# A change to a kernel

A Trainium2 kernel in Tile for eight cores. Each change is traced through the code before it is run; then its result is given, and at the end why.

## The inputs

From the reference program:

~~~python
kernel_name = 'mk_conv_preact_d1_conv_nchw8_9882b9'
_drawn_inputs = setup_float32
def setup_float32(seed: int = 0):
    np.random.seed(seed)
    _w = jnp.asarray
    def _rec_inputs():
        import jax
        import jax.numpy as jnp
        _gk = jax.random.key(0)
        x = -0.000125 + 0.9999 * jax.random.normal(jax.random.fold_in(_gk, 1), (32, 8, 256, 512), jnp.float32)
        return x
    x = _rec_inputs()
    def _L0_conv_setup():
        import jax, jax.numpy as jnp
        import numpy as np
        T, B, N, D = (32, 8, 256, 512)
        TAU = 2.0
        VTH = 1.0
        ALPHA = 4.0
        def _spike(v):
            s = jax.nn.sigmoid(ALPHA * v)
            return s + jax.lax.stop_gradient((v > 0).astype(v.dtype) - s)
        key = jax.random.key(0)
        k0, k1, k2 = jax.random.split(key, 3)
        scale = 1.0 / np.sqrt(D)
        return {'x': jax.random.normal(k0, (T, B, N, D), jnp.float32), 'tr_mx': jnp.zeros((B, N, D), jnp.float32), 'W_lif': jax.random.normal(k1, (D, D), jnp.float32) * scale, 'b_lif': jnp.zeros((D,), jnp.float32), 'W_rec': jax.random.normal(k2, (D, D), jnp.float32) * scale, 'b_rec': jnp.zeros((D,), jnp.float32)}
    _L0_conv_all = _L0_conv_setup()
    _L0_conv_in = {k: v for k, v in _L0_conv_all.items() if k in ('tr_mx', 'W_lif', 'b_lif', 'W_rec', 'b_rec', )}
    del _L0_conv_all
    return {
        "x": x,
        "L0_conv_tr_mx": _L0_conv_in["tr_mx"],
        "L0_conv_W_lif": _L0_conv_in["W_lif"],
        "L0_conv_b_lif": _L0_conv_in["b_lif"],
        "L0_conv_W_rec": _L0_conv_in["W_rec"],
        "L0_conv_b_rec": _L0_conv_in["b_rec"],
    }
def setup_float32(seed=0):
    import zlib
    import numpy as np
    out = dict(_drawn_inputs(seed))
    spreads = {'L0_conv_tr_mx': (0.0, 0.587), 'L0_conv_b_lif': (0.0, 0.1), 'L0_conv_b_rec': (0.0, 0.1)}
    factors = {}
    for name, (base, spread) in spreads.items():
        noise = np.random.default_rng([zlib.crc32(name.encode()), seed]).standard_normal(out[name].shape)
        drawn = base * np.exp(spread * noise) if base else spread * noise
        out[name] = jnp.asarray(drawn.astype(out[name].dtype))
    for name, factor in factors.items():
        out[name] = (out[name] * factor).astype(out[name].dtype)
    return out
def setup_inputs():
    return {k: jnp.asarray(v).astype(jnp.bfloat16) for k, v in setup_float32(0).items()}
~~~

## The kernel

This version passes the check below.

~~~python
import ml_dtypes
import numpy as np
from concourse import bass, mybir
from concourse.libnrt import (
    PhysicalAddress,
    get_dma_mask_from_physical,
    logical_to_physical_core_id,
)
A = mybir.AluOpType
AF = mybir.ActivationFunctionType
ET = mybir.EngineType
BF = mybir.dt.bfloat16
F32 = mybir.dt.float32
T, B, N, D = 32, 8, 256, 512
NARM = 256
RING = 5
BATCHES = [1, 1, 1, 1, 2, 2, 4, 4, 8, 8]
LOCAL = 4
def input_shard_spec():
    return {
        "x": (None, ("core_a", "core_b"), None, None),
        "L0_conv_tr_mx": (("core_a", "core_b", "hbm"), None, None),
    }
def _consts():
    c = np.zeros((128, 40), np.float32)
    c[:, 0:32] = 2.0 ** np.arange(32)[None, :]
    c[:, 32] = 1.0
    c[65, 33] = -1.0
    return c
def _constb():
    c = np.zeros((128, 384), np.float32)
    c[:, 0:128] = np.eye(128)
    c[:, [128 + 64, 128 + 65, 128 + 96]] = -1.0
    c[:, [256 + 0, 256 + 32]] = 1.0
    return c.astype(ml_dtypes.bfloat16)
def _sel():
    s = np.zeros((8, 8, 128), np.float32)
    for r in range(8):
        s[r, 2 * (r // 2) : 2 * (r // 2) + 2, :] = 1.0 / (2 * N * D)
    return s.reshape(64, 128)
def kernel(tc, ins, outs):
    nc = tc.nc
    x, out = ins["x"], outs[0]
    consts = nc.inline_tensor(_consts(), name="gn_consts")
    constb = nc.inline_tensor(_constb(), name="gn_constb")
    seld = nc.inline_tensor(_sel(), name="gn_sel")
    pid = nc.sync.partition_id()
    own = pid % 2
    batch_of, starts = {}, []
    t0 = 0
    for j, n in enumerate(BATCHES):
        starts.append(t0)
        for t in range(t0, t0 + n):
            batch_of[t] = j
        t0 += n
    with (
        tc.tile_pool(name="const", bufs=1) as cp,
        tc.tile_pool(name="work", bufs=2) as wp,
        tc.tile_pool(name="pst", bufs=1, space=bass.MemoryType.PSUM) as pst,
        tc.tile_pool(name="ps1", bufs=2, space=bass.MemoryType.PSUM) as ps1,
        tc.tile_pool(name="ps2", bufs=2, space=bass.MemoryType.PSUM) as ps2,
        tc.tile_pool(name="pss", bufs=1, space=bass.MemoryType.PSUM) as pss,
    ):
        ring = [cp.tile([128, 8, 2 * D], BF, name=f"ring{i}") for i in range(RING)]
        recvs = {j: cp.tile([8, 2 * n], F32, name=f"recv{j}") for j, n in enumerate(BATCHES) if starts[j] >= LOCAL}
        xs, xo = {}, {}
        cst = cp.tile([128, 40], F32, name="cst")
        onesn = cp.tile([128, 128], F32, name="onesn")
        half = cp.tile([128, 32], F32, name="half")
        cbf = cp.tile([128, 384], BF, name="cbf")
        sel = cp.tile([8, 128], F32, name="sel")
        wl = cp.tile([128, 4, D], BF, name="wl")
        wr = cp.tile([128, 4, D], BF, name="wr")
        bl = cp.tile([1, D], BF, name="bl")
        br = cp.tile([128, 2, D], BF, name="br")
        lst = cp.tile([128, D], BF, name="lst")
        warm = cp.tile([128, 512], BF, name="warm")
        ident = cbf[:, 0:128]
        def load_x(t):
            src = x[t, bass.ds(own, 1)].rearrange("o (p q) d -> p (o q d)", q=2)
            xs[t] = cp.tile([128, 2 * D], BF, name=f"x{t}", )
            nc.sync.dma_start(out=xs[t][:], in_=src)
        def load_other(t):
            src = x[t, bass.ds(1 - own, 1)].rearrange("o (p q) d -> p (o q d)", q=2)
            xo[t] = wp.tile([128, 2 * D], BF, name=f"xo{t}", tag="xo", bufs=4)
            nc.sync.dma_start(out=xo[t][:], in_=src)
        with (
            tc.collective(
                replica_groups=[list(range(8))],
                shared_outs=[r[:] for r in ring] + [r[:] for r in recvs.values()],
                sems=len(BATCHES) + 2 * RING + 1,
            ) as cc,
            tc.manual_schedule(),
        ):
            st_sems = cc.sems[: len(BATCHES)]
            arr_sems = cc.sems[len(BATCHES) : len(BATCHES) + RING]
            credits = cc.sems[len(BATCHES) + RING : len(BATCHES) + 2 * RING]
            told = cc.sems[-1]
            parts = {}
            negm, rstd, rs2, R = {}, {}, {}, {}
            def part(j, o=""):
                if (j, o) not in parts:
                    parts[j, o] = cp.tile([128, 2 * BATCHES[j]], F32, name=f"part{o}{j}")
                return parts[j, o]
            def add_up(t, src, o="", on_dve=False):
                j = batch_of[t]
                i = t - starts[j]
                p = part(j, o)[:, i : i + 1]
                if on_dve:
                    jd = wp.tile([128, 2 * D], BF, name="jd", bufs=1)
                    nc.vector.tensor_scalar(jd[:], src[:], 1.0, 0.0, op0=A.mult, op1=A.add, accum_out=p)
                else:
                    ja = wp.tile([128, 2 * D], BF, name="ja", bufs=1)
                    nc.scalar.activation(ja[:], src[:], AF.Identity, accum_out=p)
            def square_up(t, src, o=""):
                j = batch_of[t]
                n, i = BATCHES[j], t - starts[j]
                ja = wp.tile([128, 2 * D], BF, name="ja", bufs=1)
                nc.scalar.activation(ja[:], src[:], AF.Square, accum_out=part(j, o)[:, n + i : n + i + 1])
            def stats_send(j):
                n = BATCHES[j]
                loc = pss.tile([1, 2 * n], F32, name="loc", tag="st")
                nc.tensor.matmul(loc[:], cst[:, 32:33], part(j)[:], start=True, stop=True)
                mine = cp.tile([1, 2 * n], F32, name=f"mine{j}")
                nc.scalar.copy(mine[:], loc[:])
                inc = cc.remote_dma_broadcast_einops(
                    recvs[j][:], mine[:], remote_sem=st_sems[j], repeat="R p f -> S (R p) f"
                )
                cc.wait_inc(st_sems[j], inc, acquire=[recvs[j][:]])
            def stats_finish(j):
                n, s0 = BATCHES[j], starts[j]
                tot = pss.tile([128, 2 * n], F32, name="tot", tag="st")
                if s0 < LOCAL:
                    nc.tensor.matmul(tot[:], onesn[:], part(j)[:], start=True, stop=False)
                    nc.tensor.matmul(tot[:], onesn[:], part(j, "o")[:], start=False, stop=True)
                else:
                    nc.tensor.matmul(tot[:], sel[:], recvs[j][:], start=True, stop=True)
                ms = cp.tile([128, 2 * n], F32, name=f"ms{j}")
                m, e2 = ms[:, 0:n], ms[:, n : 2 * n]
                nm = cp.tile([128, n], F32, name=f"nm{j}")
                ve = cp.tile([128, n], F32, name=f"ve{j}")
                rd = cp.tile([128, n], F32, name=f"rd{j}")
                r2 = cp.tile([128, n], F32, name=f"r2{j}")
                sd = cp.tile([128, n], F32, name=f"sd{j}")
                rr = cp.tile([128, n], BF, name=f"rr{j}")
                for i in range(n):
                    t = s0 + i
                    negm[t] = nm[:, i : i + 1]
                    rstd[t] = rd[:, i : i + 1]
                    rs2[t] = r2[:, i : i + 1]
                    R[t] = rr[:, i : i + 1]
                nc.vector.tensor_copy(ms[:], tot[:])
                yield
                nc.vector.scalar_tensor_tensor(ve[:], m, -1.0, m, op0=A.mult, op1=A.mult)
                nc.vector.tensor_scalar(nm[:], m, -1.0, None, op0=A.mult)
                yield
                nc.vector.tensor_tensor(ve[:], ve[:], e2, op=A.add)
                nc.vector.tensor_copy(rr[64:128, :], ms[64:128, 0:n])
                yield
                nc.vector.tensor_scalar(ve[:], ve[:], 0.0, 1e-5, op0=A.max, op1=A.add)
                nc.vector.tensor_tensor(rr[96:128, :], ms[96:128, 0:n], rr[96:128, :], op=A.subtract)
                nc.gpsimd.tensor_tensor(rd[:], ve[:], half[:, 0:n], op=A.pow)
                yield
                nc.vector.tensor_tensor(sd[:], ve[:], rd[:], op=A.mult)
                nc.vector.tensor_tensor(r2[:], rd[:], cst[:, s0 : s0 + n], op=A.mult)
                yield
                nc.vector.tensor_copy(rr[0:64, :], sd[0:64, :])
                yield
                nc.vector.tensor_tensor(rr[32:64, :], sd[32:64, :], rr[32:64, :], op=A.subtract)
            pending = []
            def small(k=1):
                for _ in range(k):
                    while pending:
                        try:
                            next(pending[0])
                            break
                        except StopIteration:
                            pending.pop(0)
            xT, xm, p1, g = {}, {}, {}, {}
            state = {}
            def transposed(src):
                pt = pst.tile([128, 4, 256], BF, name="pt")
                for k in range(4):
                    for q in range(2):
                        nc.tensor.transpose(
                            pt[:, k, q * 128 : (q + 1) * 128], src[:, q * D + k * 128 : q * D + (k + 1) * 128], ident
                        )
                return pt
            def first(t):
                pt = transposed(xs[t])
                xT[t] = wp.tile([128, 4, 256], BF, name="xT", bufs=3)
                if t == 0:
                    nc.vector.tensor_scalar(
                        xT[t][:], pt[:], 1.0, 0.0, op0=A.mult, op1=A.add, accum_out=part(0)[:, 0:1]
                    )
                elif t < LOCAL:
                    nc.scalar.activation(xT[t][:], pt[:], AF.Identity, accum_out=part(batch_of[t])[:, 0:1])
                else:
                    nc.scalar.activation(xT[t][:], pt[:], AF.Copy)
            def center(t):
                xm[t] = wp.tile([128, 4, 256], BF, name="xm")
                nc.scalar.activation(xm[t][:], xT[t][:], AF.Identity, bias=negm[t])
            def shifted(t):
                nc.gpsimd.tensor_tensor(xs[t][:], xs[t][:], br[:].rearrange("p q d -> p (q d)"), op=A.add)
            def product_raw(t):
                p1[t] = ps1.tile([128, 4, 256], F32, name="p1")
                for e in range(4):
                    for k in range(4):
                        nc.tensor.matmul(
                            p1[t][:, e, :],
                            wl[:, k, e * 128 : (e + 1) * 128],
                            xT[t][:, k, :],
                            start=(k == 0 and e % 2 == 0),
                            stop=False,
                        )
            def product_bias(t):
                for e in range(4):
                    nc.tensor.matmul(
                        p1[t][:, e, :],
                        lst[:, e * 128 : (e + 1) * 128],
                        R[t].broadcast_to([128, 256]),
                        start=False,
                        stop=(e % 2 == 1),
                    )
            def charge(t):
                Y = wp.tile([128, 4, 256], F32, name="Y", bufs=1)
                nc.vector.scalar_tensor_tensor(Y[:], p1[t][:], rs2[t], state["u"][:], op0=A.mult, op1=A.add)
                state["Y"] = Y
            def gate(t):
                g[t] = wp.tile([128, 4, 256], BF, name="g")
                nc.vector.scalar_tensor_tensor(
                    g[t][:], state["Y"][:], float(2.0 ** (t + 1)), xm[t][:], op0=A.is_le, op1=A.mult
                )
            def reset(t):
                u = wp.tile([128, 4, 256], F32, name="u")
                nc.vector.scalar_tensor_tensor(
                    u[:], state["Y"][:], float(2.0 ** (t + 1)), state["Y"][:], op0=A.is_le, op1=A.mult
                )
                state["u"] = u
            p2s = {}
            def second(t):
                for q in range(2):
                    p2 = ps2.tile([128, D], F32, name="p2")
                    for k in range(4):
                        nc.tensor.matmul(
                            p2[:], g[t][:, k, q * 128 : (q + 1) * 128], wr[:, k, :], start=(k == 0), stop=(k == 3)
                        )
                    p2s[t, q] = p2
            def final(t, q):
                nc.vector.scalar_tensor_tensor(
                    ring[t % RING][:, 0, q * D : (q + 1) * D],
                    p2s.pop((t, q))[:],
                    rstd[t],
                    xs[t][:, q * D : (q + 1) * D],
                    op0=A.mult,
                    op1=A.add,
                )
            def phys(lg, r, par):
                return PhysicalAddress.from_phys(logical_to_physical_core_id(lg - lg % 8 + r, par, trn_type="TRN2"))
            def engines_for(me, peers):
                masks = {i: get_dma_mask_from_physical(me.phys, peers[i].phys) for i in range(1, 8)}
                engs = {}
                for i in sorted(masks, key=lambda i: bin(masks[i]).count("1")):
                    engs[i] = next(e for e in range(16) if masks[i] >> e & 1 and e not in engs.values())
                return engs
            def ship(t):
                s, nxt = t % RING, (t + 1) % RING
                slot = ring[s]
                for arm in tc.SwitchCoreId([ET.Pool], n=NARM):
                    lg, par = arm.logical, arm.node_id_4 & 1
                    r = lg % 8
                    peers = [phys(lg, i, par) for i in range(8)]
                    if r != 0:
                        mask = get_dma_mask_from_physical(arm.pa.phys, peers[0].phys)
                        if t >= RING:
                            cc.wait_inc(credits[s], 1, block_collective=True)
                        cc.remote_dma(
                            slot[:, r, :],
                            slot[:, 0, :],
                            remote_sem=arr_sems[s],
                            pid=peers[0].pnc,
                            routing_id=peers[0].rid,
                            dma_engine_mask=mask,
                        )
                    else:
                        if t == 0:
                            cc.wait_entry_barrier(synchronizes=[slot[:]])
                        if RING <= t + 1 < T:
                            engs = engines_for(arm.pa, peers)
                            cc.remote_sem_update(
                                credits[nxt],
                                pid=peers[1].pnc,
                                routing_id=peers[1].rid,
                                dma_engine_mask=1 << engs[1],
                                release=[ring[nxt][:]],
                                local_sem=told,
                            )
                            cc.remote_dma_fused(
                                [
                                    bass.RemoteDMATransfer(
                                        dma_engine_mask=1 << engs[i],
                                        srcs=[],
                                        dsts=[
                                            bass.Dst(None, rid=peers[i].rid, pnc=peers[i].pnc, write_sem=credits[nxt].sem)
                                        ],
                                        alu_op=bass.HOSTGEN_ALU_COPY,
                                    )
                                    for i in range(2, 8)
                                ],
                                local_sem=told,
                            )
                        if t == T - 1:
                            cc.wait_inc(told, 7 * (T - RING), block_collective=True)
                        tot = sum(bin(get_dma_mask_from_physical(p.phys, peers[0].phys)).count("1") for p in peers[1:])
                        cc.wait_inc(arr_sems[s], tot, acquire=[slot[:]])
            def store(t):
                with tc.If(pid == 0):
                    nc.sync.dma_start(out=out[t].rearrange("b (p q) d -> p b (q d)", q=2), in_=ring[t % RING][:])
            nc.vector.memset(warm[:], 0.0)
            nc.vector.memset(onesn[:], 1.0 / (2 * N * D))
            nc.vector.memset(half[:], -0.5)
            mem = cp.tile([128, 2 * D], BF, name="mem")
            nc.scalar.dma_start(out=cbf[:], in_=constb[:, :])
            nc.scalar.dma_start(out=wl[:], in_=ins["L0_conv_W_lif"][:, :].rearrange("(k p) e -> p k e", p=128))
            nc.scalar.dma_start(out=bl[:], in_=ins["L0_conv_b_lif"][:].rearrange("(o d) -> o d", o=1))
            nc.scalar.activation(warm[:, 0:8], warm[:, 0:8], AF.Square)
            load_x(0)
            load_other(0)
            nc.gpsimd.dma_start(out=cst[:], in_=consts[:, :])
            load_x(1)
            load_other(1)
            nc.sync.dma_start(out=mem[:], in_=ins["L0_conv_tr_mx"][0].rearrange("(p q) d -> p (q d)", q=2))
            load_x(2)
            load_other(2)
            nc.sync.dma_start(out=wr[:], in_=ins["L0_conv_W_rec"][:, :].rearrange("(k p) e -> p k e", p=128))
            nc.gpsimd.dma_start(
                out=br[:],
                in_=ins["L0_conv_b_rec"][:].rearrange("(o q d) -> o q d", o=1, q=1).broadcast_to([128, 2, D]),
            )
            nc.sync.dma_start(out=sel[:], in_=seld[bass.ds(pid * 8, 8), :])
            load_x(3)
            load_other(3)
            for t in range(4, T):
                load_x(t)
            wps = ps2.tile([128, D], F32, name="p2")
            for i in range(8):
                nc.tensor.matmul(wps[:], warm[:, 0:128], warm[:], start=True, stop=True)
            first(0)
            square_up(0, xs[0])
            add_up(0, xo[0], "o", True)
            square_up(0, xo[0], "o")
            rows = ps2.tile([128, D], F32, name="p2")
            for k in range(4):
                nc.tensor.matmul(rows[:], cbf[:, 128:256], wl[:, k, :], start=(k == 0), stop=False)
            nc.tensor.matmul(rows[:], cbf[0:1, 256:384], bl[:], start=False, stop=True)
            rowh = wp.tile([128, D], BF, name="rowh", bufs=1)
            nc.scalar.copy(rowh[:], rows[:])
            nc.vector.scalar_tensor_tensor(lst[:], rowh[:], cst[:, 33:34], rows[:], op0=A.mult, op1=A.add)
            product_raw(0)
            fin = stats_finish(0)
            for _ in fin:
                pass
            memt = transposed(mem)
            u0 = wp.tile([128, 4, 256], F32, name="u")
            nc.scalar.activation(u0[:], memt[:], AF.Copy)
            state["u"] = u0
            center(0)
            product_bias(0)
            shifted(0)
            add_up(1, xo[1], "o", True)
            first(1)
            square_up(1, xs[1])
            square_up(1, xo[1], "o")
            done = LOCAL
            def ahead(k):
                nonlocal done
                for _ in range(k):
                    if done < T:
                        add_up(done, xs[done])
                        square_up(done, xs[done])
                        done += 1
                        if done == T or batch_of[done] != batch_of[done - 1]:
                            stats_send(batch_of[done - 1])
            def ship_out(t):
                ship(t)
                store(t)
            for t in range(T):
                late = t < LOCAL
                charge(t)
                if late:
                    product_raw(t + 1)
                    first(t + 2)
                    if t + 2 < LOCAL:
                        square_up(t + 2, xs[t + 2])
                        square_up(t + 2, xo[t + 2], "o")
                    if t > 0:
                        final(t - 1, 1)
                        ship_out(t - 1)
                    gate(t)
                    if starts[batch_of[t + 1]] == t + 1:
                        pending.append(stats_finish(batch_of[t + 1]))
                        small()
                    second(t)
                    reset(t)
                    small()
                    if t + 2 < LOCAL:
                        add_up(t + 2, xo[t + 2], "o", True)
                    small(2)
                    final(t, 0)
                    small(9)
                    product_bias(t + 1)
                    center(t + 1)
                    shifted(t + 1)
                    ahead(1 if t < 2 else 2)
                    continue
                if t + 2 < T:
                    j = batch_of[t + 2]
                    if starts[j] == t + 2:
                        pending.append(stats_finish(j))
                        small()
                    first(t + 2)
                if t > 0:
                    final(t - 1, 1)
                    ship_out(t - 1)
                small()
                gate(t)
                small()
                if t + 1 < T:
                    center(t + 1)
                    shifted(t + 1)
                    product_raw(t + 1)
                    product_bias(t + 1)
                second(t)
                reset(t)
                small()
                final(t, 0)
                small(9)
                ahead(2 if t % 2 else 1)
            final(T - 1, 1)
            ship_out(T - 1)
~~~

## The check

Each version is built for the chip and then run in the instruction-level simulator with its race detector on. The run must end, and the outputs must be finite and agree with the reference within bounds. A version can fail by a data race, a semaphore race, a deadlock, NaN or inf, wrong values, a read of memory that it has not written, or a refusal by the build. The simulator fills memory that was never written with NaN and refuses most reads of bytes that still belong to an earlier tile. Tile gives a tile its slot at its first write; tiles of one tag take their slots in the order in which the code first writes them, while other ready work may be reordered; a deadlock over slots is found when the kernel is built.

## Change 1, to the kernel above

~~~diff
--- before.py
+++ after.py
@@ -14,8 +14,10 @@
 T, B, N, D = 32, 8, 256, 512
 NARM = 256
 RING = 5
-BATCHES = [1, 1, 1, 1, 2, 2, 4, 4, 8, 8]
+EARLY = 12
+BATCHES = [1, 1, 1, 1, 2, 2, 2, 2, 4, 8, 8]
 LOCAL = 4
+SUMMED = 6
 def input_shard_spec():
     return {
         "x": (None, ("core_a", "core_b"), None, None),
@@ -76,9 +78,11 @@
         lst = cp.tile([128, D], BF, name="lst")
         warm = cp.tile([128, 512], BF, name="warm")
         ident = cbf[:, 0:128]
-        def load_x(t):
+        def load_x(t, paced=False):
             src = x[t, bass.ds(own, 1)].rearrange("o (p q) d -> p (o q d)", q=2)
-            xs[t] = cp.tile([128, 2 * D], BF, name=f"x{t}", )
+            xs[t] = cp.tile([128, 2 * D], BF, name=f"x{t}")
+            if paced:
+                nc.gpsimd.memset(xs[t][0:1, 0:2], 0.0)
             nc.sync.dma_start(out=xs[t][:], in_=src)
         def load_other(t):
             src = x[t, bass.ds(1 - own, 1)].rearrange("o (p q) d -> p (o q d)", q=2)
@@ -188,13 +192,16 @@
                 return pt
             def first(t):
                 pt = transposed(xs[t])
-                xT[t] = wp.tile([128, 4, 256], BF, name="xT", bufs=3)
+                xT[t] = wp.tile([128, 4, 256], BF, name="xT", bufs=5)
                 if t == 0:
                     nc.vector.tensor_scalar(
                         xT[t][:], pt[:], 1.0, 0.0, op0=A.mult, op1=A.add, accum_out=part(0)[:, 0:1]
                     )
-                elif t < LOCAL:
-                    nc.scalar.activation(xT[t][:], pt[:], AF.Identity, accum_out=part(batch_of[t])[:, 0:1])
+                elif t < SUMMED:
+                    i = t - starts[batch_of[t]]
+                    nc.scalar.activation(
+                        xT[t][:], pt[:], AF.Identity, accum_out=part(batch_of[t])[:, i : i + 1]
+                    )
                 else:
                     nc.scalar.activation(xT[t][:], pt[:], AF.Copy)
             def center(t):
@@ -202,9 +209,10 @@
                 nc.scalar.activation(xm[t][:], xT[t][:], AF.Identity, bias=negm[t])
             def shifted(t):
                 nc.gpsimd.tensor_tensor(xs[t][:], xs[t][:], br[:].rearrange("p q d -> p (q d)"), op=A.add)
-            def product_raw(t):
-                p1[t] = ps1.tile([128, 4, 256], F32, name="p1")
-                for e in range(4):
+            def product_raw(t, part=range(4)):
+                if t not in p1:
+                    p1[t] = ps1.tile([128, 4, 256], F32, name="p1")
+                for e in part:
                     for k in range(4):
                         nc.tensor.matmul(
                             p1[t][:, e, :],
@@ -319,68 +327,87 @@
             nc.vector.memset(warm[:], 0.0)
             nc.vector.memset(onesn[:], 1.0 / (2 * N * D))
             nc.vector.memset(half[:], -0.5)
+            wact = cp.tile([128, 8], F32, name="wact")
+            nc.vector.memset(wact[:], 0.0)
             mem = cp.tile([128, 2 * D], BF, name="mem")
             nc.scalar.dma_start(out=cbf[:], in_=constb[:, :])
             nc.scalar.dma_start(out=wl[:], in_=ins["L0_conv_W_lif"][:, :].rearrange("(k p) e -> p k e", p=128))
             nc.scalar.dma_start(out=bl[:], in_=ins["L0_conv_b_lif"][:].rearrange("(o d) -> o d", o=1))
-            nc.scalar.activation(warm[:, 0:8], warm[:, 0:8], AF.Square)
+            nc.scalar.activation(wact[:], wact[:], AF.Square)
             load_x(0)
             load_other(0)
             nc.gpsimd.dma_start(out=cst[:], in_=consts[:, :])
+            nc.sync.dma_start(out=mem[:], in_=ins["L0_conv_tr_mx"][0].rearrange("(p q) d -> p (q d)", q=2))
             load_x(1)
             load_other(1)
-            nc.sync.dma_start(out=mem[:], in_=ins["L0_conv_tr_mx"][0].rearrange("(p q) d -> p (q d)", q=2))
             load_x(2)
             load_other(2)
             nc.sync.dma_start(out=wr[:], in_=ins["L0_conv_W_rec"][:, :].rearrange("(k p) e -> p k e", p=128))
-            nc.gpsimd.dma_start(
+            nc.sync.dma_start(
                 out=br[:],
                 in_=ins["L0_conv_b_rec"][:].rearrange("(o q d) -> o q d", o=1, q=1).broadcast_to([128, 2, D]),
             )
             nc.sync.dma_start(out=sel[:], in_=seld[bass.ds(pid * 8, 8), :])
             load_x(3)
             load_other(3)
-            for t in range(4, T):
+            for t in range(4, EARLY):
                 load_x(t)
             wps = ps2.tile([128, D], F32, name="p2")
-            for i in range(8):
+            for i in range(9):
                 nc.tensor.matmul(wps[:], warm[:, 0:128], warm[:], start=True, stop=True)
+            rows = ps2.tile([128, D], F32, name="p2")
+            for k in range(4):
+                nc.tensor.matmul(rows[:], cbf[:, 128:256], wl[:, k, :], start=(k == 0), stop=False)
+            nc.tensor.matmul(rows[:], cbf[0:1, 256:384], bl[:], start=False, stop=True)
             first(0)
             square_up(0, xs[0])
             add_up(0, xo[0], "o", True)
             square_up(0, xo[0], "o")
-            rows = ps2.tile([128, D], F32, name="p2")
-            for k in range(4):
-                nc.tensor.matmul(rows[:], cbf[:, 128:256], wl[:, k, :], start=(k == 0), stop=False)
-            nc.tensor.matmul(rows[:], cbf[0:1, 256:384], bl[:], start=False, stop=True)
+            product_raw(0, range(2))
+            memt = transposed(mem)
+            u0 = wp.tile([128, 4, 256], F32, name="u")
+            nc.vector.tensor_copy(u0[:], memt[:])
+            state["u"] = u0
+            fin = stats_finish(0)
+            for _ in range(4):
+                next(fin)
+            product_raw(0, range(2, 4))
             rowh = wp.tile([128, D], BF, name="rowh", bufs=1)
             nc.scalar.copy(rowh[:], rows[:])
             nc.vector.scalar_tensor_tensor(lst[:], rowh[:], cst[:, 33:34], rows[:], op0=A.mult, op1=A.add)
-            product_raw(0)
-            fin = stats_finish(0)
             for _ in fin:
                 pass
-            memt = transposed(mem)
-            u0 = wp.tile([128, 4, 256], F32, name="u")
-            nc.scalar.activation(u0[:], memt[:], AF.Copy)
-            state["u"] = u0
             center(0)
+            shifted(0)
+            first(1)
             product_bias(0)
-            shifted(0)
-            add_up(1, xo[1], "o", True)
-            first(1)
             square_up(1, xs[1])
             square_up(1, xo[1], "o")
+            add_up(1, xo[1], "o", True)
             done = LOCAL
+            loaded = EARLY
+            to_send = []
             def ahead(k):
                 nonlocal done
                 for _ in range(k):
                     if done < T:
-                        add_up(done, xs[done])
+                        if done < SUMMED:
+                            first(done)
+                        else:
+                            add_up(done, xs[done])
                         square_up(done, xs[done])
                         done += 1
                         if done == T or batch_of[done] != batch_of[done - 1]:
-                            stats_send(batch_of[done - 1])
+                            to_send.append(batch_of[done - 1])
+            def send_ready():
+                while to_send:
+                    stats_send(to_send.pop(0))
+            def paced(k):
+                nonlocal loaded
+                for _ in range(k):
+                    if loaded < T:
+                        load_x(loaded, True)
+                        loaded += 1
             def ship_out(t):
                 ship(t)
                 store(t)
@@ -389,28 +416,29 @@
                 charge(t)
                 if late:
                     product_raw(t + 1)
-                    first(t + 2)
+                    if t + 2 >= SUMMED or t + 2 < LOCAL:
+                        first(t + 2)
                     if t + 2 < LOCAL:
                         square_up(t + 2, xs[t + 2])
                         square_up(t + 2, xo[t + 2], "o")
-                    if t > 0:
-                        final(t - 1, 1)
-                        ship_out(t - 1)
+                    send_ready()
                     gate(t)
+                    reset(t)
                     if starts[batch_of[t + 1]] == t + 1:
                         pending.append(stats_finish(batch_of[t + 1]))
                         small()
                     second(t)
-                    reset(t)
-                    small()
+                    small(3)
+                    final(t, 0)
                     if t + 2 < LOCAL:
                         add_up(t + 2, xo[t + 2], "o", True)
-                    small(2)
-                    final(t, 0)
                     small(9)
                     product_bias(t + 1)
+                    final(t, 1)
                     center(t + 1)
+                    ship_out(t)
                     shifted(t + 1)
+                    paced(2)
                     ahead(1 if t < 2 else 2)
                     continue
                 if t + 2 < T:
@@ -418,8 +446,9 @@
                     if starts[j] == t + 2:
                         pending.append(stats_finish(j))
                         small()
-                    first(t + 2)
-                if t > 0:
+                    if t + 2 >= SUMMED:
+                        first(t + 2)
+                if t > LOCAL:
                     final(t - 1, 1)
                     ship_out(t - 1)
                 small()
@@ -431,10 +460,12 @@
                     product_raw(t + 1)
                     product_bias(t + 1)
                 second(t)
+                send_ready()
                 reset(t)
                 small()
                 final(t, 0)
                 small(9)
-                ahead(2 if t % 2 else 1)
+                paced(2)
+                ahead(2 if t % 2 or t in (4, 8) else 1)
             final(T - 1, 1)
             ship_out(T - 1)
~~~

### Trace

1. Hunks in order.
 - `BATCHES` gets 11 entries, with `EARLY` and `SUMMED` added: recv, part and ms tiles, one more st semaphore.
 - `load_x` gains `paced`: a GpSimd memset of `xs[t][0:1, 0:2]`.
 - `first`: tag xT goes from 3 to 5 slots, and accumulates sums for t < 6 in column i.
 - `product_raw` gains a `part` range: the p1 banks.
 - Preamble: `wact`, `mem` and `br` loads on sync, 12 early loads, `rows` earlier, `product_raw(0)` split, u0 on DVE.
 - `ahead`, `send_ready`, `paced`: later sends and loads.
 - Loop: final/ship of t now in late iteration t, reset earlier, conditional `first`.

2. Batches: 1+1+1+1+2+2+2+2+4+8+8 = 32, with starts 0,1,2,3,4,6,8,10,12,16,24. The widest read of `cst` is `cst[:, 24:32]`, inside the 32 power columns. Semaphores requested: 11+10+1 = 22. `st_sems`, `arr_sems` and `credits` slice by `len(BATCHES)` and `told` is `cc.sems[-1]`, so none overlap.

3. Does SBUF still hold it? Bytes per partition:
 - Ring 5×16384 = 81920; x 32×2048 = 65536; together 147456.
 - cst 160, onesn 512, half 128, cbf 768, sel 512, wl 4096, wr 4096, bl 1024, br 2048, lst 1024, warm 1024, mem 2048, wact 32: 17472.
 - Work: xo 8192, ja 2048, jd 2048, xT 10240, xm 4096, Y 4096, u 8192, g 4096, rowh 1024: 44032.
 - Small tiles padded to 32 bytes: recv 288, part 416, part "o" 128, mine 288, ms 416, and six sets of 11×32 = 2112: 3648.
 - Sum 212608. The Trainium skill's SBUF page gives 224 KiB less 16 KiB of DMA scratch, 212992. This leaves a few hundred bytes at most. It fits on printed lines, but a hidden reservation could matter.

4. PSUM banks: pt 1, p1 2×2, p2 2, st 1, total 8, unchanged. Split `product_raw(0, range(2))` writes e=0,1, all of bank 0; `range(2, 4)` writes bank 1. `start=(k == 0 and e % 2 == 0)` fires on e=0 and e=2. By the skill's PSUM page a first_mm clears the bits of its own bank only, so the second half leaves the first half's sums alone. The parameter `part` hides the function only inside `product_raw`, which does not call it.

5. Preamble order. PE: wps, rows, transposes of xs[0], e=0,1, transposes of mem, tot, e=2,3, transposes of xs[1], bias. The single pt is freed by DVE's xT copy, then by `nc.vector.tensor_copy(u0[:], memt[:])`, which reads bf16 PSUM and writes fp32 SBUF and is legal. p2 slots: wps and rows; rows is read by `rowh` and `lst` before `second(0)` takes both slots. `next(fin)` four times reaches the pow; the remaining loop sets sd, r2 and rr before `product_bias(0)`. `lst` is written before that too. wact is memset before its Square.

6. Could xT's slot order lock up, since 4 is now written before 3? First writes run: 0, 1, 2 (t=0), 4 (ahead at t=0), 3 (t=1), 5 (ahead at t=1), 6 (t=4), 7 and so on. Tile 5 needs tile 0's slot; its readers `product_raw(0)` and `center(0)` precede the loop. Tile 6 takes 1's slot, last read at t=0. Tile 8 (t=6) takes 3's, read at t=2. Tile 10 (t=8) takes 5's, read at t=4. All readers come earlier, so five slots suffice.

7. Are `xT[4]` and `xT[5]` there? `product_raw(4)` runs at t=3 and `product_raw(5)` at t=4; both were written by ahead at t=0 and t=1. The conditions skip `first(4)` and `first(5)` in the loop and resume with 6. No tile is built twice or missed. Their sums land in `part(4)[:, 0:1]` and `[:, 1:2]`, the squares in columns 2 and 3: all four are filled before the send.

8. Loads against reads. Loaded after iteration t: 14, 16, 18, 20, 22, ..., 32 at t=9. `done`: 5, 6, 8, 10, 12, 14, 15, 17, 19, 21, ..., 32 at t=17. It never passes the loaded count. The memset and the DMA over it are a tracked write-after-write on one tile, so the DMA lands last. `shifted(t + 1)` is always behind the raw reads of xs[t+1] by `first` and `square_up`: both are called in an earlier iteration or in the preamble, and for the `square_up` of tiles from 4 on done is at least t+2 by then.

9. Sends against finishes. Batch 4: completed t=1, sent t=2, finished t=3. Batch 5: completed t=2, sent t=3, finished t=4. Batch 6: sent t=4, finished t=6. Batch 7: sent t=5, finished t=8. Batch 8: done passes 16 at t=7, sent t=8, finished t=10. Batch 9: sent t=12, finished t=14. Batch 10: sent t=18, finished t=22. Every recv tile is acquired before `tot` reads it. The single st bank alternates safely, because the tot matmul and its copy are in one generator step.

10. Generator steps: seven calls end `stats_finish`. Late iterations give 1+3+9, and later ones at least 1+1+1+9, so rr, nm and r2 are complete before `product_bias` and `center`. Local statistics for t+1 need the partner sum: `add_up(1)` precedes the loop, 2 is added at t=0, 3 at t=1.

11. Moved final and ship: t=0..3 do both halves and ship in their own iteration. `if t > LOCAL` skips t=4, whose predecessor is already shipped. At t=5 `final(4, 1)` runs; 31 is shipped after the loop. Each `p2s.pop` occurs once, before its slot is retaken. Reset before `second` reads only Y, which charge(t+1) overwrites later.

12. Could cores wait on each other? Rank 0's `arr_sems` wait in ship(t) needs peers' ship(t), at the same program position. Peers' statistics needed up to there come from rank 0's sends at earlier positions: batch 5 is sent at t=3 before ship(3). The credit for slot t is issued in ship(t-1) and releases after store(t-5). Paced loads sit on sync behind store(t), and their memsets on Pool behind ship(t); neither wait depends on later work. `told` gets 27×7 = 189, matching `7 * (T - RING)`. The first remote operation is still ship(0), before any send. No cycle appears.

13. `br` now goes through sync, a plain bf16 broadcast source without cast, which the skill's DMA page permits on HWDGE. The wps loop of 9 is harmless.

14. Forecast: the riskiest new access is `first(4)` writing xT before `first(3)`, closed by `bufs=5` and the earlier reads of tile 0. The thin point is the few hundred bytes of SBUF left. A pass is expected; a refusal for space is the main alternative.

Verdict before the run: it passes the check (chance of passing: 76 in 100).

### Result

The version passed the check.

## Why change 1 passed

A near version read memory that it had not written, or went out of bounds:

~~~text
concourse.bass_interp.WorkerFailure: Worker process crashed during simulation: 1 (exit code 1), 2 (exit code 1), 3 (exit code 1), 4 (exit code 1), 5 (exit code 1), 6 (exit code 1), 7 (exit code 1), 8 (exit code 1)
Worker 1 raised RuntimeError: Attempt to read data for sbuf tensor recv6_121 (id: 13) accessed memory that's uninitialized
(The other workers' errors are in this exception's `raised`, and on stderr.)
~~~

From that version to this one:

~~~diff
--- before.py
+++ after.py
@@ -16,5 +16,5 @@
 RING = 5
 EARLY = 12
-BATCHES = [1, 1, 1, 1, 2, 2, 4, 4, 8, 8]
+BATCHES = [1, 1, 1, 1, 2, 2, 2, 2, 4, 8, 8]
 LOCAL = 4
 SUMMED = 6
@@ -467,5 +467,5 @@
                 small(9)
                 paced(2)
-                ahead(2 if t % 2 else 1)
+                ahead(2 if t % 2 or t in (4, 8) else 1)
             final(T - 1, 1)
             ship_out(T - 1)
~~~

Rule, from the settled tool facts: `cc.wait_inc` executes nothing by default. Accesses of its `acquire=` buffer that come later in the program wait for the count, and earlier ones do not. So `stats_send(j)` must stand before `stats_finish(j)`, whose matmul reads `recvs[j]`.

The change put a queue between `ahead` and the send. A batch completed by `ahead` at the end of t is sent by `send_ready()` at t+1. In iterations from 4 on this comes after that iteration's `pending.append(stats_finish(j))` and `small()`; the late iterations call `send_ready()` before them. A batch finished from iteration 4 on must therefore be complete by two iterations before its finish.

In the near version batch 6 holds tiles 8 to 11. `done` goes 5, 6, 8, 10, 11, 13, so the batch completes at t=5. It is finished at the top of t=6 and sent later in t=6. The matmul reads a `recv6` that nothing has filled, as the message says.

Here batch 6 is tiles 8 and 9: complete at t=3, sent at t=4, finished at t=6. The extra steps in `2 if t % 2 or t in (4, 8) else 1` matter for batch 9 (tiles 16 to 23): complete at t=11, sent at t=12, finished at t=14. With the old pacing it would complete at t=13 and be sent too late (not run).

The starting kernel called `stats_send` inside `ahead`, so there t=5 was early enough.

On a chip. No chip run of this version is shown, and a pass in the simulator leaves that open.

The trace in hindsight. The forecast was right. Step 9 decided it: it listed send and finish for every receiving batch (completion only for some) and found each send ahead of its finish. The recount agrees: sends at t=2, 3, 4, 5, 8, 12, 18 and finishes at t=3, 4, 6, 8, 10, 14, 22. One detail of step 12 is false: from t=4 on, `ship_out(t)` runs only in the next iteration, so the paced loads of iteration t sit behind store(t-1) and their memsets behind ship(t-1), not store(t) and ship(t). Its conclusion is unaffected, because those waits are on earlier work still. Step 14 named the xT slot order as the riskiest access, while the near run shows the thin place was the send-before-finish order. The result settles the doubt over the few hundred spare bytes of step 3: the build found room. Step 12's freedom from deadlock held in the run too.

To carry over. When a send is moved from where its data is completed into a queue drained later in the loop, list for every batch the iteration of completion, of send and of first receive-buffer read, and check that the send and its `acquire` come first in the program.
